# A change to a kernel

A Trainium2 kernel in raw Bass. Each change is traced through the code before it is run; then its result is given, and at the end why.

## The inputs

From the reference program:

~~~python
kernel_name = 'mk_xattn_seq_d2_seqx_r8_c1c2a3'
~~~

The reference program's inputs, by name, type and shape:

~~~text
x: float32 [128, 64, 160]
ctx_2048: float32 [128, 64, 256]
L0_xattn_Wq: float32 [160, 160]
L0_xattn_Wk: float32 [160, 256]
L0_xattn_Wv: float32 [160, 256]
L0_xattn_Wk_ip: float32 [160, 256]
L0_xattn_Wv_ip: float32 [160, 256]
L0_xattn_Wo: float32 [160, 160]
L0_xattn_bo: float32 [160]
L1_xattn_a1_wq: float32 [160, 1280]
L1_xattn_a1_wk: float32 [160, 1280]
L1_xattn_a1_wv: float32 [160, 1280]
L1_xattn_a1_wo: float32 [1280, 160]
L1_xattn_a1_bo: float32 [160]
L1_xattn_a2_wq: float32 [160, 1280]
L1_xattn_a2_wk: float32 [256, 1280]
L1_xattn_a2_wv: float32 [256, 1280]
L1_xattn_a2_wo: float32 [1280, 160]
L1_xattn_a2_bo: float32 [160]
L1_xattn_ff_w1: float32 [160, 1280]
L1_xattn_ff_b1: float32 [1280]
L1_xattn_ff_w2: float32 [640, 160]
L1_xattn_ff_b2: float32 [160]
L1_xattn_ln1_g: float32 [160]
L1_xattn_ln1_b: float32 [160]
L1_xattn_ln2_g: float32 [160]
L1_xattn_ln2_b: float32 [160]
L1_xattn_ln3_g: float32 [160]
L1_xattn_ln3_b: float32 [160]
~~~

## The kernel

This version passes the check below. Parts that the changes do not touch are left out, as marked.

~~~python
from contextlib import ExitStack
import numpy as np
from concourse import mybir
import concourse.bass as bass
F32 = mybir.dt.float32
F32R = mybir.dt.float32r
ALU = mybir.AluOpType
ACT = mybir.ActivationFunctionType
AX = mybir.AxisListType
P = 128
SEQS, SEQ, DIM, CTX = 128, 64, 160, 256
TOKENS = SEQS * SEQ
TILES = 4
GROUP = TILES * P
GROUPS = TOKENS // GROUP
REM = DIM - P
# ... lines 17 to 19 left out
UNITS = 10
# ... lines 21 to 24 left out
def back(g, u, n):
    return (g, u - n) if u >= n else (g - 1, u - n + UNITS)
def real(g):
    return not (isinstance(g, int) and g < 0)
# ... lines 29 to 35 left out
class Loads:
    def __init__(self, nc):
        self.staged = [nc.alloc_semaphore(f"w_staged{i}") for i in range(2)]
        self.rounded = nc.alloc_semaphore("w_rounded")
        self.split = nc.alloc_semaphore("w_split")
        self.loaded = nc.alloc_semaphore("w_loaded")
        self.arrivals, self.jobs, self.plain = [0, 0], 0, 0
def split_weights(nc, tag, loads, jobs, plain):
    with ExitStack() as ctx:
        width = max(w for _, w, _, _ in jobs)
        stage = [ctx.enter_context(nc.sbuf_tensor(f"{tag}_stage{i}", [P, width], F32)) for i in range(2)]
        before, arrived = loads.jobs, []
        for n, (_, _, _, lo) in enumerate(jobs):
# ... lines 49 to 65 left out
        def _(pool):
            for tile, source in plain:
                pool.dma_start(tile, source).then_inc(loads.loaded, 16)
            pool.wait_ge(loads.loaded, loads.plain)
        @block.scalar
        def _(act):
            for n, (source, w, hi, lo) in enumerate(jobs):
                act.wait_ge(loads.staged[n % 2], arrived[n])
                act.activation(hi, stage[n % 2][:, 0:w], ACT.Copy).then_inc(loads.rounded, 1)
        @block.vector
        def _(dve):
            for n, (source, w, hi, lo) in enumerate(jobs):
                dve.wait_ge(loads.rounded, before + n + 1)
                if lo is None:
                    for r in (REM, 3 * REM):
                        part = dve.tensor_tensor(hi[r:r + REM, :], stage[n % 2][r:r + REM, 0:w],
                                                 hi[r:r + REM, :].bitcast(F32), ALU.subtract)
                else:
                    part = dve.tensor_tensor(lo, stage[n % 2][:, 0:w], hi.bitcast(F32), ALU.subtract)
                part.then_inc(loads.split, 1)
def row(v):
    return v.rearrange("(a n) -> a n", a=1).broadcast_to([P, v.shape[0]])
class Softmax:
    def __init__(self, nc, ctx, tag):
        def sem(name):
            return nc.alloc_semaphore(f"{tag}_{name}")
        def sb(name, shape):
            return ctx.enter_context(nc.sbuf_tensor(f"{tag}_{name}", shape, F32))
        def pb(name):
            return ctx.enter_context(nc.psum_tensor(f"{tag}_{name}", [P, 512], F32))
        self.scores = [pb(f"scores{i}") for i in range(2)]
        self.turned = [pb(f"turned{i}") for i in range(2)]
        self.out = pb("out")
        self.y = pb("y")
        self.proj = [pb(f"proj{i}") for i in range(2)]
# ... lines 101 to 107 left out
        self.probT = [sb(f"probT{i}", [P, BLOCKS, P]) for i in range(2)]
# ... lines 109 to 118 left out
        self.copied_b = sem("copied_b")
        self.valued = sem("valued")
# ... lines 121 to 126 left out
    def maximum_and_shift(self, dve, g, u):
        r, s = u % 2, self.scores[u % 2][:].rearrange("p (k j) -> p k j", j=64)
        g2, u2 = back(g, u, 2)
        dve.wait_ge(self.scored, g * UNITS + u + 1)
        if real(g2):
# ... lines 132 to 134 left out
        if real(g2):
            dve.wait_ge(self.normed, g2 * UNITS + u2 + 1)
        dve.tensor_tensor(self.e[r][:], s, self.top[:, r, :].unsqueeze(2).broadcast_to([P, BLOCKS, 64]),
                          ALU.subtract).then_inc(self.shifted, 1)
    def sum_and_invert(self, dve, g, u):
        r = u % 2
        g2, u2 = back(g, u, 2)
        dve.wait_ge(self.exped, g * UNITS + u + 1)
        dve.tensor_reduce(self.total[:, r, :], self.e[r][:], axis=AX.X, op=ALU.add).then_inc(self.summed, 1)
        dve.wait_ge(self.summed, g * UNITS + u + 1)
        dve.reciprocal(self.inverse[:, r, :], self.total[:, r, :]).then_inc(self.inverted, 1)
        dve.wait_ge(self.inverted, g * UNITS + u + 1)
        if real(g2):
            dve.wait_ge(self.normed, g2 * UNITS + u2 + 1)
        dve.tensor_tensor(self.factor[:, r, :, :], self.inverse[:, r, :].unsqueeze(2).broadcast_to([P, BLOCKS, 2]),
                          self.own[:].unsqueeze(1).broadcast_to([P, BLOCKS, 2]), ALU.mult).then_inc(self.factored, 1)
    def copy_b(self, dve, g, u):
        g2, u2 = back(g, u, 2)
        dve.wait_ge(self.transposed, 2 * (g * UNITS + u) + 2)
        if real(g2):
            dve.wait_ge(self.valued, g2 * UNITS + u2 + 1)
        dve.tensor_copy(self.probT[u % 2][:, 4:8, :], self.turned[1][:].rearrange("p (k i) -> p k i", i=P))\
           .then_inc(self.copied_b, 1)
    def exponential(self, act, g, u, scale):
        act.wait_ge(self.shifted, g * UNITS + u + 1)
        act.activation(self.e[u % 2][:], self.e[u % 2][:], ACT.Exp, scale=scale).then_inc(self.exped, 1)
    def copy_a(self, act, g, u):
        g2, u2 = back(g, u, 2)
        act.wait_ge(self.transposed, 2 * (g * UNITS + u) + 1)
        if real(g2):
# ... lines 165 to 170 stand in the diff
        pool.wait_ge(self.factored, g * UNITS + u + 1)
        if real(g2):
            pool.wait_ge(self.transposed, 2 * (g2 * UNITS + u2 + 1))
        pool.tensor_tensor(self.prob[r][:].rearrange("p k (b j) -> p k b j", b=2),
                           self.e[r][:].unsqueeze(2).broadcast_to([P, BLOCKS, 2, 64]),
                           self.factor[:, r, :, :].unsqueeze(3).broadcast_to([P, BLOCKS, 2, 64]),
                           ALU.mult).then_inc(self.normed, 1)
    def transpose(self, pe, identity, g, u):
        pe.wait_ge(self.normed, g * UNITS + u + 1)
        g1, u1 = back(g, u, 1)
        for half, copied in enumerate((self.copied_a, self.copied_b)):
            if real(g1):
                pe.wait_ge(copied, g1 * UNITS + u1 + 1)
            for k in range(4):
                last = pe.transpose(self.turned[half][:, k * P:(k + 1) * P],
                                    self.prob[u % 2][:, 4 * half + k, :], identity[:])
            last.then_inc(self.transposed, 1)
class Norm:
    def __init__(self, nc, ctx, tag):
        def sem(name):
            return nc.alloc_semaphore(f"{tag}_{name}")
        def sb(name, shape, dt=F32):
            return ctx.enter_context(nc.sbuf_tensor(f"{tag}_{name}", shape, dt))
        self.x = sb("x", [P, TILES, DIM])
        self.xr = sb("xr", [P, TILES, DIM])
        self.xo = sb("xo", [P, TILES, DIM])
        self.hat = sb("hat", [P, TILES, DIM])
# ... lines 198 to 203 left out
        self.ahead = sb("ahead", [P, 1])
        self.gain, self.shift, self.bias = sb("gain", [P, DIM]), sb("shift", [P, DIM]), sb("bias", [P, DIM])
        self.hi = sb("hi", [P, 2, GROUP], F32R)
        self.lo = sb("lo", [P, GROUP], F32R)
        self.arrived = sem("arrived")
        self.again = sem("again")
        self.stored = sem("stored")
# ... lines 211 to 218 left out
        self.turned = sem("turned")
        self.rounded = sem("rounded")
        self.split = sem("split")
        self.resid = sem("resid")
        self.multiplied = sem("multiplied")
        self.added = sem("added")
# ... lines 225 to 232 left out
    def load_again(self, sp, x_in, g):
        if real(g - 1):
            sp.wait_ge(self.added, TILES * g)
        sp.dma_start(self.xr[:], x_in[g]).then_inc(self.again, 16)
    def store(self, sp, x_out, g):
        sp.wait_ge(self.added, TILES * (g + 1))
        sp.dma_start(x_out[g], self.xo[:]).then_inc(self.stored, 16)
# ... lines 240 to 249 left out
    def inverse_root(self, pool, g):
# ... lines 251 to 253 left out
        pool.tensor_tensor(self.rstd[:], self.mv[:, :, 1], self.eps[:], ALU.add).then_inc(self.veps, 1)
        pool.wait_ge(self.veps, g + 1)
        pool.tensor_tensor(self.rstd[:], self.rstd[:], self.power[:], ALU.pow).then_inc(self.root, 1)
    def normalise(self, dve, g, t):
# ... lines 258 to 262 left out
        dve.tensor_scalar(self.hat[:, t, :], self.x[:, t, :], self.mv[:, t, 0:1], self.rstd[:, t:t + 1],
                          ALU.subtract, ALU.mult).then_inc(self.hatted, 1)
# ... lines 265 to 278 left out
    def transpose(self, pe, identity, banks, g, part):
        pe.wait_ge(self.ready, 2 * g + 2)
        for t in range(TILES):
            last = pe.transpose(banks[part][:, t * P:(t + 1) * P], self.n[:, t, part * P:(part + 1) * P], identity[:])
        last.then_inc(self.turned, 1)
    def round_hi(self, act, banks, g, part):
        act.wait_ge(self.turned, 2 * g + part + 1)
        act.activation(self.hi[:, part, :], banks[part][:], ACT.Copy).then_inc(self.rounded, 1)
    def rest_lo(self, dve, banks, g, part):
        dve.wait_ge(self.rounded, 2 * g + part + 1)
        if part == 0:
            dve.tensor_tensor(self.lo[:], banks[0][:], self.hi[:, 0, :].bitcast(F32), ALU.subtract)\
               .then_inc(self.split, 1)
        else:
            dve.tensor_tensor(self.hi[64:P, 1, :], banks[1][64:P, :], self.hi[64:P, 1, :].bitcast(F32),
                              ALU.subtract).then_inc(self.split, 1)
# ... lines 295 to 298 left out
    def add(self, dve, bank, g, t):
        dve.wait_ge(self.multiplied, TILES * g + t + 1)
        if t == 0:
            dve.wait_ge(self.resid, g + 1)
            if real(g - 1):
                dve.wait_ge(self.stored, 16 * g)
        dve.tensor_tensor(self.xo[:, t, :], bank[:, 0:DIM], self.xr[:, t, :], ALU.add).then_inc(self.added, 1)
def attention(nc, tag, loads, x_dram, ctx_dram, out_dram, identity, wq, wk, wv, wo, bo, gain, shift):
# ... lines 307 to 309 left out
    with ExitStack() as ctx:
        def sem(name):
            return nc.alloc_semaphore(f"{tag}_{name}")
        def sb(name, shape, dt=F32):
            return ctx.enter_context(nc.sbuf_tensor(f"{tag}_{name}", shape, dt))
        q_hi, q_lo, q_rem = (sb(f"wq_{n}", [P, INNER], F32R) for n in ("hi", "lo", "rem"))
# ... lines 316 to 322 left out
            k_hi, k_lo, k_rem = (sb(f"wk_{n}", [P, INNER], F32R) for n in ("hi", "lo", "rem"))
            v_hi, v_lo, v_rem = (sb(f"wv_{n}", [P, INNER], F32R) for n in ("hi", "lo", "rem"))
            for w, hi, lo, rem in ((wk, k_hi, k_lo, k_rem), (wv, v_hi, v_lo, v_rem)):
                jobs += [(w[0:P, :], INNER, hi[:], lo[:]), (w[P:DIM, :], INNER, rem[:], None)]
        wo_sb = sb("wo", [P, UNITS, DIM])
# ... lines 328 to 331 left out
        sm = Softmax(nc, ctx, tag + "_sm")
        queries = [sb(f"queries{i}", [P, GROUP]) for i in range(2)]
        keys = [sb(f"keys{i}", [P, BLOCKS, P]) for i in range(2)]
        values = sb("values", [P, TILES, INNER])
        outs = sb("outs", [P, UNITS, GROUP])
        q_out = sem("q_out")
        k_out = sem("k_out")
        v_out = sem("v_out")
# ... lines 340 to 342 left out
        v_in = sem("v_in")
        o_in = sem("o_in")
        zeros = sem("zeros")
        if cross:
            c_x = sb("c_x", [P, TILES, CTX])
            c_hi, c_lo = sb("c_hi", [P, 2, GROUP], F32R), sb("c_lo", [P, 2, GROUP], F32R)
            ctx_in = ctx_dram.rearrange("(g t p) c -> g p t c", t=TILES, p=P)
            c_arrived = sem("c_arrived")
# ... lines 351 to 359 left out
        def _(sp):
# ... lines 361 to 364 left out
            def body(g, front, tail, ahead):
                if isinstance(g, int) and g == 0:
                    ln.load(sp, x_in, 0)
                    if cross:
                        load_ctx(0)
                if ahead:
                    ln.load(sp, x_in, g + 1)
                    if cross:
                        load_ctx(g + 1)
                if tail:
                    ln.store(sp, x_out, g - 1)
                if front:
                    ln.load_again(sp, x_in, g)
# ... lines 378 to 380 left out
        def _(pool):
# ... lines 382 to 384 left out
            def body(g, front, tail, ahead):
                if isinstance(g, int) and g == 0:
                    ln.inverse_root(pool, 0)
                    ln.affine(pool, 0)
                for s in range(UNITS):
                    u1 = s - 1
                    if u1 < 0 and tail:
                        sm.normalise(pool, g - 1, UNITS - 1)
                    elif u1 >= 0 and front:
                        sm.normalise(pool, g, u1)
                    if s == 2 and tail:
                        ln.residual(pool, g - 1)
                    if s == 6 and ahead:
                        ln.inverse_root(pool, g + 1)
                    if s == 8 and ahead:
                        ln.affine(pool, g + 1)
# ... lines 401 to 506 left out
        def _(pe):
# ... lines 508 to 535 left out
            def project_values(g, s):
                pe.wait_ge(q_in, g * UNITS + s + 1)
                for i, (t, c0, n) in enumerate(v_slots[s]):
# ... lines 539 to 546 left out
                    for k, (w, moving) in enumerate(parts):
                        last = pe.matmul(sm.proj[s % 2][:, i * n:(i + 1) * n], w, moving,
                                         start=k == 0, stop=k == len(parts) - 1)
                last.then_inc(v_out, 1)
            def score(g, u):
# ... lines 552 to 557 left out
                for t in range(TILES):
                    for b in range(2):
                        seq = 2 * t + b
                        last = pe.matmul(sm.scores[u % 2][b * 64:(b + 1) * 64, t * P:(t + 1) * P],
# ... lines 562 to 564 left out
            def times_values(g, u):
# ... lines 566 to 571 left out
                for t in range(TILES):
                    for h in range(2):
                        head = 2 * u + h
                        last = pe.matmul(sm.out[h * 64:(h + 1) * 64, t * P:(t + 1) * P],
# ... lines 576 to 578 left out
            def project_out(g, t):
                pe.wait_ge(o_in, g * UNITS + UNITS)
                if t > 0:
                    pe.wait_ge(ln.added, TILES * g + t)
                elif real(g - 2):
                    pe.wait_ge(ln.added, TILES * g)
                for u in range(UNITS):
                    last = pe.matmul(sm.y[:, 0:DIM], outs[:, u, t * P:(t + 1) * P], wo_sb[:, u, :],
                                     start=u == 0, stop=u == UNITS - 1)
                last.then_inc(ln.multiplied, 1)
            def turn(g, part):
                if real(g - 1):
                    if part == 0:
                        pe.wait_ge(k_in_a, g * UNITS)
                        pe.wait_ge(k_in_b, g * UNITS)
                    else:
                        pe.wait_ge(v_in, g * UNITS)
                ln.transpose(pe, identity, sm.proj, g, part)
            def turn_context(g, c):
# ... lines 598 to 602 left out
                for t in range(TILES):
                    last = pe.transpose(c_bank[c][:, t * P:(t + 1) * P], c_x[:, t, c * P:(c + 1) * P], identity[:])
                last.then_inc(c_turned, 1)
            def body(g, front, tail, ahead):
# ... lines 607 to 644 left out
def feed_forward(nc, tag, loads, x_dram, out_dram, identity, w1, b1, w2, b2, gain, shift):
    x_in = x_dram.rearrange("(g t p) c -> g p t c", t=TILES, p=P)
    x_out = out_dram.rearrange("(g t p) c -> g p t c", t=TILES, p=P)
    with ExitStack() as ctx:
        def sem(name):
            return nc.alloc_semaphore(f"{tag}_{name}")
        def sb(name, shape, dt=F32):
            return ctx.enter_context(nc.sbuf_tensor(f"{tag}_{name}", shape, dt))
        def pb(name):
            return ctx.enter_context(nc.psum_tensor(f"{tag}_{name}", [P, 512], F32))
        w_hi, w_lo, w_rem = (sb(f"w1_{n}", [P, 2 * FF], F32R) for n in ("hi", "lo", "rem"))
# ... lines 656 to 672 left out
        def _(sp):
            def body(g, front, tail, ahead):
                if isinstance(g, int) and g == 0:
                    ln.load(sp, x_in, 0)
                if ahead:
                    ln.load(sp, x_in, g + 1)
                if tail:
                    ln.store(sp, x_out, g - 1)
                if front:
                    ln.load_again(sp, x_in, g)
# ... lines 683 to 685 left out
        def _(pool):
            ln.constants(pool)
            def body(g, front, tail, ahead):
                if isinstance(g, int) and g == 0:
                    ln.inverse_root(pool, 0)
                    ln.affine(pool, 0)
                if ahead:
                    ln.inverse_root(pool, g + 1)
                if front:
                    ln.residual(pool, g)
                if ahead:
                    ln.affine(pool, g + 1)
# ... lines 698 to 701 left out
        def _(act):
            def body(g, front, tail, ahead):
                if front:
                    for part in range(2):
                        ln.round_hi(act, banks, g, part)
                    for j in range(FF_CHUNKS):
                        g2, j2 = chunk_back(g, j, 2) if j >= 2 else (g - 1, FF_CHUNKS - 1)
                        act.wait_ge(g_out, g * FF_CHUNKS + j + 1)
                        if real(g2):
                            act.wait_ge(gated, g2 * FF_CHUNKS + j2 + 1)
                        act.activation(gate[j % 2][:], psg[j % 2][:], ACT.Gelu,
                                       bias=b1_sb[:, FF_CHUNKS + j:FF_CHUNKS + j + 1]).then_inc(gelued, 1)
            over_groups(act, body)
        @block.vector
        def _(dve):
            def body(g, front, tail, ahead):
# ... lines 718 to 728 left out
                for j in range(FF_CHUNKS):
                    if front:
                        dve.wait_ge(gelued, g * FF_CHUNKS + j + 1)
                        dve.wait_ge(a_out, g * FF_CHUNKS + j + 1)
                        dve.scalar_tensor_tensor(hidden[:, j, :], psa[j % 2][:], b1_sb[:, j:j + 1], gate[j % 2][:],
                                                 ALU.add, ALU.mult).then_inc(gated, 1)
# ... lines 735 to 742 left out
        def _(pe):
            def body(g, front, tail, ahead):
                if front:
                    if real(g - 1):
                        pe.wait_ge(ln.split, 2 * g)
                    for part in range(2):
                        ln.transpose(pe, identity, banks, g, part)
                if tail:
                    pe.wait_ge(gated, g * FF_CHUNKS)
                    for t in range(TILES):
                        if t >= 2:
                            pe.wait_ge(ln.added, TILES * (g - 1) + t - 1)
                        elif not isinstance(g, int) or g > 1:
                            pe.wait_ge(ln.added, TILES * (g - 1))
                        for j in range(FF_CHUNKS):
                            last = pe.matmul(psy[t % 2][:, 0:DIM], hidden[:, j, t * P:(t + 1) * P], w2_sb[:, j, :],
                                             start=j == 0, stop=j == FF_CHUNKS - 1)
                        last.then_inc(ln.multiplied, 1)
                if front:
                    pe.wait_ge(ln.split, 2 * g + 2)
                    for j in range(FF_CHUNKS):
                        g2, j2 = (g, j - 2) if j >= 2 else (g - 1, FF_CHUNKS - 1)
                        for bank, c, done in ((psg[j % 2], FF_CHUNKS + j, g_out), (psa[j % 2], j, a_out)):
                            if real(g2):
                                pe.wait_ge(gated, g2 * FF_CHUNKS + j2 + 1)
                            cols = slice(c * P, (c + 1) * P)
                            parts = [(w_hi, ln.hi[:, 0, :]), (w_lo, ln.hi[:, 0, :]), (w_hi, ln.lo[:]),
                                     (w_rem, ln.hi[:, 1, :])]
                            for n, (w, moving) in enumerate(parts):
                                last = pe.matmul(bank[:], w[:, cols], moving, start=n == 0, stop=n == len(parts) - 1)
                            last.then_inc(done, 1)
            over_groups(pe, body)
def ip_attention(nc, tag, loads, x_dram, ctx_dram, out_dram, identity, mask, wq, wk, wv, wo, bo):
    quads, pair = 5, 2 * P
    x_in = x_dram.rearrange("(g t p) c -> g p t c", t=TILES, p=P)
    ctx_in = ctx_dram.rearrange("(g t p) c -> g p t c", t=TILES, p=P)
    x_out = out_dram.rearrange("(g t p) c -> g p t c", t=TILES, p=P)
    with ExitStack() as ctx:
        def sem(name):
            return nc.alloc_semaphore(f"{tag}_{name}")
        def sb(name, shape, dt=F32):
            return ctx.enter_context(nc.sbuf_tensor(f"{tag}_{name}", shape, dt))
        q_hi, q_lo, q_rem = (sb(f"wq_{n}", [P, 2 * P], F32R) for n in ("hi", "lo", "rem"))
# ... lines 786 to 792 stand in the diff
        split_weights(nc, tag, loads, jobs, [
            (wv_sb[:], wv.rearrange("(c p) n -> p c n", p=P)), (wo_sb[:], wo.rearrange("(c p) n -> p c n", p=P)),
            (mask_sb[:], mask), (bias[:], row(bo))])
        sm = Softmax(nc, ctx, tag + "_sm")
        x = sb("x", [P, TILES, DIM])
        xn = sb("xn", [P, TILES, 2 * P])
        xr = sb("xr", [P, TILES, DIM])
        xo = sb("xo", [P, TILES, DIM])
        hi, lo = sb("hi", [P, 2, GROUP], F32R), sb("lo", [P, GROUP], F32R)
        c_x = sb("c_x", [P, TILES, CTX])
        c_t = sb("c_t", [P, 2, GROUP])
        c_hi, c_lo = sb("c_hi", [P, 2, GROUP], F32R), sb("c_lo", [P, 2, GROUP], F32R)
# ... lines 805 to 807 left out
        values = sb("values", [P, TILES, HEADS, 32])
        outs = sb("outs", [P, 2, GROUP])
        arrived, again, stored, c_arrived = sem("arrived"), sem("again"), sem("stored"), sem("c_arrived")
        spread = sem("spread")
        turned = sem("turned")
        rounded = sem("rounded")
        split = sem("split")
        c_kept = sem("c_kept")
        q_out, q_in = sem("q_out"), sem("q_in")
        k_out, k_in = sem("k_out"), sem("k_in")
        v_out, v_in = sem("v_out"), sem("v_in")
        masked = sem("masked")
        zeros = sem("zeros")
        o_in = sem("o_in")
        resid = sem("resid")
        multiplied, added = sem("multiplied"), sem("added")
        block = ctx.enter_context(nc.Block())
        @block.sync
        def _(sp):
            def load(g):
                if real(g - 1):
                    sp.wait_ge(spread, 2 * g)
                sp.dma_start(x[:], x_in[g]).then_inc(arrived, 16)
                if real(g - 1):
                    sp.wait_ge(turned, 4 * g)
                sp.dma_start(c_x[:], ctx_in[g]).then_inc(c_arrived, 16)
            def body(g, front, tail, ahead):
                if isinstance(g, int) and g == 0:
                    load(0)
                if ahead:
                    load(g + 1)
                if tail:
                    sp.wait_ge(added, TILES * g)
                    sp.dma_start(x_out[g - 1], xo[:]).then_inc(stored, 16)
                if front:
                    if real(g - 1):
                        sp.wait_ge(added, TILES * g)
                    sp.dma_start(xr[:], x_in[g]).then_inc(again, 16)
            over_groups(sp, body)
            sp.wait_ge(stored, 16 * GROUPS)
# ... lines 848 to 854 stand in the diff
                        sm.normalise(pool, *back(g, s, 1))
                    if s == 2 and tail:
                        pool.wait_ge(again, 16 * g)
                        pool.tensor_tensor(xr[:], xr[:], bias[:].unsqueeze(1).broadcast_to([P, TILES, DIM]),
                                           ALU.add).then_inc(resid, 1)
            over_groups(pool, body)
        @block.scalar
        def _(act):
            def spread_x(g):
                act.wait_ge(arrived, 16 * (g + 1))
                if real(g - 1):
                    act.wait_ge(turned, 4 * (g - 1) + 2)
# ... lines 867 to 890 stand in the diff
                            if real(g - 1):
                                act.wait_ge(sm.scored, g * UNITS)
                            act.activation(queries[:, c, :], sm.proj[c][:], ACT.Copy).then_inc(q_in, 1)
                        for c in range(2):
                            act.wait_ge(k_out, 2 * g + c + 1)
# ... lines 896 to 913 stand in the diff
            sm.constants(dve)
            def diagonal_keys(g, u):
                tp, q = divmod(u, quads)
                g2, u2 = back(g, u, 2)
                if u == 0:
                    dve.wait_ge(k_in, 2 * g + 2)
                if real(g2):
# ... lines 921 to 992 stand in the diff
                    pe.wait_ge(split, 4 * g + 3 + c)
                    parts = [(q_hi, hi[:, 0, :]), (q_lo, hi[:, 0, :]), (q_hi, lo[:]), (q_rem, hi[:, 1, :])]
                    for n, (w, moving) in enumerate(parts):
                        last = pe.matmul(sm.proj[c][:], w[:, cols], moving, start=n == 0, stop=n == len(parts) - 1)
                    last.then_inc(q_out, 1)
                for c in range(2):
                    cols = slice(c * P, (c + 1) * P)
                    pe.wait_ge(q_in, 2 * g + c + 1)
                    parts = [(w[:, k, cols], m[:, k, :]) for w, m in ((k_hi, c_hi), (k_lo, c_hi), (k_hi, c_lo))
                             for k in range(2)]
                    for n, (w, moving) in enumerate(parts):
                        last = pe.matmul(sm.proj[c][:], w, moving, start=n == 0, stop=n == len(parts) - 1)
                    last.then_inc(k_out, 1)
            def project_values(g):
                for tp in range(2):
                    pe.wait_ge(k_in, 2 * g + tp + 1)
                    for i in range(2):
                        t = 2 * tp + i
                        for c in range(2):
                            last = pe.matmul(sm.proj[tp][:, i * DIM:(i + 1) * DIM], c_t[:, c, t * P:(t + 1) * P],
                                             wv_sb[:, c, :], start=c == 0, stop=c == 1)
                    last.then_inc(v_out, 1)
            def score(g, u):
                tp, q = divmod(u, quads)
                g2, u2 = back(g, u, 2)
                pe.wait_ge(q_in, 2 * g + 2)
                pe.wait_ge(masked, g * UNITS + u + 1)
                if real(g2):
                    pe.wait_ge(sm.shifted, g2 * UNITS + u2 + 1)
                for i in range(2):
                    for b in range(2):
                        first = (2 * tp + i) * P + b * 64
                        last = pe.matmul(sm.scores[u % 2][b * 64:(b + 1) * 64, i * 256:(i + 1) * 256],
                                         queries[:, q // 4, first:first + 64],
                                         diagonal[u % 2][:, 2 * i + b, :, :], start=True, stop=True)
                last.then_inc(sm.scored, 1)
            def times_values(g, u):
                tp, q = divmod(u, quads)
                pe.wait_ge(sm.copied_a, g * UNITS + u + 1)
                pe.wait_ge(sm.copied_b, g * UNITS + u + 1)
# ... lines 1033 to 1073 stand in the diff
        identity = ctx.enter_context(nc.sbuf_tensor("identity_sb", [P, P], F32))
        ready = nc.alloc_semaphore("identity_ready")
        loads = Loads(nc)
        x1, x2, x3 = (nc.dram_tensor(f"x{n}", [TOKENS, DIM], F32).ap() for n in (1, 2, 3))
        with nc.Block() as block:
            @block.sync
            def _(sp):
                sp.dma_start(identity[:], a["identity"]).then_inc(ready, 16)
                sp.wait_ge(ready, 16)
        ip_attention(nc, "ip", loads, a["x"], a["ctx"], x1, identity, a["mask"],
                     a["ip_wq"], a["ip_wk"], a["ip_wv"], a["ip_wo"], a["ip_bo"])
        attention(nc, "self", loads, x1, None, x2, identity, a["a1_wq"], a["a1_wk"], a["a1_wv"], a["a1_wo"], a["a1_bo"],
                  a["ln1_g"], a["ln1_b"])
        attention(nc, "cross", loads, x2, a["ctx"], x3, identity, a["a2_wq"], a["a2_wk"], a["a2_wv"], a["a2_wo"], a["a2_bo"],
                  a["ln2_g"], a["ln2_b"])
        feed_forward(nc, "ff", loads, x3, out, identity, a["ff_w1"], a["ff_b1"], a["ff_w2"], a["ff_b2"],
                     a["ln3_g"], a["ln3_b"])
def layout(inputs):
    def padded(w, rows, cols):
        out = np.zeros((rows, cols), w.dtype)
        out[:w.shape[0], :w.shape[1]] = w
        return out
    get = {k: np.asarray(v) for k, v in inputs.items()}
    a = {"x": get["x"].reshape(TOKENS, DIM), "ctx": get["ctx_2048"].reshape(TOKENS, CTX)}
# ... lines 1098 to 1112 stand in the diff
    from concourse.bass_utils import run_bass_kernel_spmd
    nc = bacc.Bacc("TRN2", target_bir_lowering=False, num_devices=1)
    arrays = {f"in_{k}": v for k, v in layout(inputs).items()}
    a = {k[3:]: nc.dram_tensor(k, v.shape, mybir.dt.from_np(v.dtype), kind="ExternalInput").ap()
         for k, v in arrays.items()}
    out = nc.dram_tensor("out", [TOKENS, DIM], F32, kind="ExternalOutput").ap()
    build(nc, a, out)
    got = run_bass_kernel_spmd(nc, [arrays], core_ids=[0])
    return got.results[0]["out"].reshape(SEQS, SEQ, DIM)
~~~

## The check

Each version is built for the chip and then run in the instruction-level simulator with its race detector on. The run must end, and the outputs must be finite and agree with the reference within bounds. A version can fail by a data race, a semaphore race, a deadlock, NaN or inf, wrong values, a read of memory that it has not written, or a refusal by the build. The simulator fills memory that was never written with NaN and refuses most reads of bytes that still belong to an earlier tile.

## Change 1, to the kernel above

~~~diff
--- before.py
+++ after.py
@@ -165,6 +165,11 @@
             act.wait_ge(self.valued, g2 * UNITS + u2 + 1)
         act.activation(self.probT[u % 2][:, 0:4, :], self.turned[0][:].rearrange("p (k i) -> p k i", i=P),
                        ACT.Copy).then_inc(self.copied_a, 1)
+    def copy_both(self, act, g, u):
+        self.copy_a(act, g, u)
+        act.wait_ge(self.transposed, 2 * (g * UNITS + u) + 2)
+        act.activation(self.probT[u % 2][:, 4:8, :], self.turned[1][:].rearrange("p (k i) -> p k i", i=P),
+                       ACT.Copy).then_inc(self.copied_b, 1)
     def normalise(self, pool, g, u):
         r = u % 2
         g2, u2 = back(g, u, 2)
@@ -786,7 +791,7 @@
         k_hi, k_lo = sb("wk_hi", [P, 2, 2 * P], F32R), sb("wk_lo", [P, 2, 2 * P], F32R)
         wv_sb = sb("wv", [P, 2, DIM])
         wo_sb = sb("wo", [P, 2, DIM])
-        mask_sb = sb("mask", [P, 4, 4])
+        mask_sb = sb("mask", [P, quads, 4])
         bias = sb("bias", [P, DIM])
         jobs = [(wq[0:P, :], 2 * P, q_hi[:], q_lo[:]), (wq[P:DIM, :], 2 * P, q_rem[:], None)] \
             + [(wk[c * P:(c + 1) * P, :], 2 * P, k_hi[:, c, :], k_lo[:, c, :]) for c in range(2)]
@@ -848,7 +853,6 @@
         @block.gpsimd
         def _(pool):
             pool.memset(values[:], 0.0).then_inc(zeros, 1)
-            pool.memset(outs[:], 0.0).then_inc(zeros, 1)
             def body(g, front, tail, ahead):
                 for s in range(UNITS):
                     if front if s >= 1 else tail:
@@ -867,24 +871,21 @@
                 act.activation(xn[:, :, 0:P], x[:, :, 0:P], ACT.Copy).then_inc(spread, 1)
                 act.activation(xn[:, :, P:2 * P].rearrange("p t (c r) -> p t c r", c=COPIES),
                                  x[:, :, P:DIM].unsqueeze(2).broadcast_to([P, TILES, COPIES, REM]), ACT.Copy).then_inc(spread, 1)
+            def round_hi(g, part):
+                act.wait_ge(turned, 4 * g + part + 1)
+                if part < 2:
+                    act.activation(hi[:, part, :], sm.proj[part][:], ACT.Copy).then_inc(rounded, 1)
+                else:
+                    act.activation(c_hi[:, part - 2, :], sm.proj[part - 2][:], ACT.Copy).then_inc(rounded, 1)
+                    act.activation(c_t[:, part - 2, :], sm.proj[part - 2][:], ACT.Copy).then_inc(c_kept, 1)
             def body(g, front, tail, ahead):
                 if isinstance(g, int) and g == 0:
                     spread_x(0)
+                    for part in range(4):
+                        round_hi(0, part)
                 for s in range(UNITS):
                     if s == 5 and ahead:
                         spread_x(g + 1)
-                    if s == 0 and front:
-                        for part in range(2):
-                            act.wait_ge(turned, 4 * g + part + 1)
-                            act.activation(hi[:, part, :], sm.proj[part][:], ACT.Copy).then_inc(rounded, 1)
-                        for c in range(2):
-                            act.wait_ge(turned, 4 * g + 2 + c + 1)
-                            act.activation(c_hi[:, c, :], sm.proj[c][:], ACT.Copy).then_inc(rounded, 1)
-                            act.activation(c_t[:, c, :], sm.proj[c][:], ACT.Copy).then_inc(c_kept, 1)
-                    if front if s >= 3 else tail:
-                        sm.copy_a(act, *back(g, s, 3))
-                    if front if s >= 1 else tail:
-                        sm.exponential(act, *back(g, s, 1), 8 ** -0.5)
                     if s == 0 and front:
                         for c in range(2):
                             act.wait_ge(q_out, 2 * g + c + 1)
@@ -896,18 +897,21 @@
                             if real(g - 1):
                                 act.wait_ge(masked, g * UNITS)
                             act.activation(keys[:, c, :], sm.proj[c][:], ACT.Copy).then_inc(k_in, 1)
+                    if front if s >= 3 else tail:
+                        sm.copy_both(act, *back(g, s, 3))
+                    if s in (8, 9) and ahead:
+                        round_hi(g + 1, 2 * (s - 8))
+                        round_hi(g + 1, 2 * (s - 8) + 1)
+                    if front if s >= 1 else tail:
+                        sm.exponential(act, *back(g, s, 1), 8 ** -0.5)
                     for at, there, tp in ((8, front, 0), (3, tail, 1)):
                         if s == at and there:
                             go = g if tp == 0 else g - 1
                             act.wait_ge(sm.valued, go * UNITS + 5 * tp + 5)
-                            if isinstance(g, int) and g == 0:
-                                act.wait_ge(zeros, 2)
                             if tp == 0 and real(g - 1):
                                 act.wait_ge(multiplied, TILES * g)
-                            toks = slice(tp * pair, (tp + 1) * pair)
-                            act.activation(outs[:, 0, toks], sm.out[:, 0:pair], ACT.Copy).then_inc(o_in, 1)
-                            act.activation(outs[0:REM, 1, toks], sm.out[0:REM, pair:2 * pair], ACT.Copy)\
-                               .then_inc(o_in, 1)
+                            act.activation(outs[:, :, tp * pair:(tp + 1) * pair],
+                                           sm.out[:].rearrange("p (c n) -> p c n", c=2), ACT.Copy).then_inc(o_in, 1)
             over_groups(act, body)
         @block.vector
         def _(dve):
@@ -921,72 +925,79 @@
                     dve.wait_ge(sm.scored, g2 * UNITS + u2 + 1)
                 seqs = keys[:, q // 4, tp * pair:(tp + 1) * pair].rearrange("p (b j) -> p b j", j=64)
                 dve.tensor_tensor(diagonal[u % 2][:], seqs.unsqueeze(2).broadcast_to([P, 4, 4, 64]),
-                                  mask_sb[:, q % 4, :].unsqueeze(1).unsqueeze(3).broadcast_to([P, 4, 4, 64]),
+                                  mask_sb[:, q, :].unsqueeze(1).unsqueeze(3).broadcast_to([P, 4, 4, 64]),
                                   ALU.mult).then_inc(masked, 1)
-            def body(g, front, tail, ahead):
+            def rest_lo(g, part):
+                dve.wait_ge(rounded, 4 * g + part + 1)
+                if part == 0:
+                    dve.tensor_tensor(lo[:], sm.proj[0][:], hi[:, 0, :].bitcast(F32), ALU.subtract).then_inc(split, 1)
+                elif part == 1:
+                    dve.tensor_tensor(hi[64:P, 1, :], sm.proj[1][64:P, :], hi[64:P, 1, :].bitcast(F32),
+                                      ALU.subtract).then_inc(split, 1)
+                else:
+                    dve.wait_ge(c_kept, 2 * g + part - 1)
+                    dve.tensor_tensor(c_lo[:, part - 2, :], sm.proj[part - 2][:],
+                                      c_hi[:, part - 2, :].bitcast(F32), ALU.subtract).then_inc(split, 1)
+            def values_in(g, tp):
+                dve.wait_ge(v_out, 2 * g + tp + 1)
+                if isinstance(g, int) and g == 0:
+                    dve.wait_ge(zeros, 1)
+                else:
+                    dve.wait_ge(sm.valued, g * UNITS)
+                for h in range(4):
+                    last = dve.tensor_copy(
+                        values[:, 2 * tp:2 * tp + 2, h::4, 8 * h:8 * h + 8],
+                        sm.proj[tp][:, 0:2 * DIM].rearrange("p (t q h d) -> p t q h d", t=2, h=4, d=8)[:, :, :, h, :])
+                    last.then_inc(v_in, 1)
+            def add(g, t):
+                dve.wait_ge(multiplied, TILES * g + t + 1)
+                if t == 0:
+                    dve.wait_ge(resid, g + 1)
+                    if real(g - 1):
+                        dve.wait_ge(stored, 16 * g)
+                dve.tensor_tensor(xo[:, t, :], sm.y[:, 0:DIM], xr[:, t, :], ALU.add).then_inc(added, 1)
+            def body(g, front, tail, ahead):
+                if isinstance(g, int) and g == 0:
+                    for part in range(4):
+                        rest_lo(0, part)
                 for s in range(UNITS):
-                    if s == 0 and front:
-                        for part in range(4):
-                            dve.wait_ge(rounded, 4 * g + part + 1)
-                            if part == 0:
-                                dve.tensor_tensor(lo[:], sm.proj[0][:], hi[:, 0, :].bitcast(F32), ALU.subtract)\
-                                   .then_inc(split, 1)
-                            elif part == 1:
-                                dve.tensor_tensor(hi[64:P, 1, :], sm.proj[1][64:P, :], hi[64:P, 1, :].bitcast(F32),
-                                                  ALU.subtract).then_inc(split, 1)
-                            else:
-                                dve.wait_ge(c_kept, 2 * g + part - 1)
-                                dve.tensor_tensor(c_lo[:, part - 2, :], sm.proj[part - 2][:],
-                                                  c_hi[:, part - 2, :].bitcast(F32), ALU.subtract).then_inc(split, 1)
                     if s == 0 and tail:
                         sm.maximum_and_shift(dve, g - 1, UNITS - 1)
+                    if s in (4, 5) and tail:
+                        add(g - 1, 2 * (s - 4))
+                    if s == 0 and tail:
+                        sm.sum_and_invert(dve, g - 1, UNITS - 1)
                     if front:
                         diagonal_keys(g, s)
-                    if front and s >= 1:
+                    if s in (4, 5) and tail:
+                        add(g - 1, 2 * (s - 4) + 1)
+                    if s in (8, 9) and ahead:
+                        rest_lo(g + 1, 2 * (s - 8))
+                        rest_lo(g + 1, 2 * (s - 8) + 1)
+                    if s >= 1 and front:
                         sm.maximum_and_shift(dve, g, s - 1)
-                    if front if s >= 3 else tail:
-                        sm.copy_b(dve, *back(g, s, 3))
                     if s == 3 and front:
-                        for tp in range(2):
-                            dve.wait_ge(v_out, 2 * g + tp + 1)
-                            if isinstance(g, int) and g == 0:
-                                dve.wait_ge(zeros, 2)
-                            else:
-                                dve.wait_ge(sm.valued, g * UNITS)
-                            for h in range(4):
-                                last = dve.tensor_copy(
-                                    values[:, 2 * tp:2 * tp + 2, h::4, 8 * h:8 * h + 8],
-                                    sm.proj[tp][:, 0:2 * DIM].rearrange("p (t q h d) -> p t q h d", t=2, h=4, d=8)
-                                    [:, :, :, h, :])
-                                last.then_inc(v_in, 1)
-                    if s == 4 and tail:
-                        for t in range(TILES):
-                            dve.wait_ge(multiplied, TILES * (g - 1) + t + 1)
-                            if t == 0:
-                                dve.wait_ge(resid, g)
-                                if not isinstance(g, int) or g > 1:
-                                    dve.wait_ge(stored, 16 * (g - 1))
-                            dve.tensor_tensor(xo[:, t, :], sm.y[:, 0:DIM], xr[:, t, :], ALU.add).then_inc(added, 1)
-                    if front if s >= 1 else tail:
-                        sm.sum_and_invert(dve, *back(g, s, 1))
+                        values_in(g, 0)
+                        values_in(g, 1)
+                    if s >= 1 and front:
+                        sm.sum_and_invert(dve, g, s - 1)
             over_groups(dve, body)
         @block.tensor
         def _(pe):
-            def turn(g):
-                for part in range(4):
-                    bank = sm.proj[part % 2]
-                    if part < 2:
-                        pe.wait_ge(spread, 2 * g + 2)
-                        if real(g - 1):
-                            pe.wait_ge(v_in, 8 * g)
-                    else:
-                        pe.wait_ge(c_arrived, 16 * (g + 1))
-                        pe.wait_ge(split, 4 * g + part - 1)
-                    for t in range(TILES):
-                        cols = slice((part % 2) * P, (part % 2 + 1) * P)
-                        source = xn[:, t, cols] if part < 2 else c_x[:, t, cols]
-                        last = pe.transpose(bank[:, t * P:(t + 1) * P], source, identity[:])
-                    last.then_inc(turned, 1)
+            def turn(g, part):
+                bank = sm.proj[part % 2]
+                if part < 2:
+                    pe.wait_ge(spread, 2 * g + 2)
+                    if real(g - 1):
+                        pe.wait_ge(v_in, 8 * g)
+                else:
+                    pe.wait_ge(c_arrived, 16 * (g + 1))
+                    pe.wait_ge(split, 4 * g + part - 1)
+                for t in range(TILES):
+                    cols = slice((part % 2) * P, (part % 2 + 1) * P)
+                    source = xn[:, t, cols] if part < 2 else c_x[:, t, cols]
+                    last = pe.transpose(bank[:, t * P:(t + 1) * P], source, identity[:])
+                last.then_inc(turned, 1)
             def project_queries_and_keys(g):
                 for c in range(2):
                     cols = slice(c * P, (c + 1) * P)
@@ -1033,41 +1044,47 @@
                 if u == 0:
                     pe.wait_ge(v_in, 8 * (g + 1))
                 if q == 0 and (tp == 1 or real(g - 1)):
-                    pe.wait_ge(o_in, 4 * g + 2 * tp)
-                rows, col = (slice(32 * q, 32 * q + 32), 0) if q < 4 else (slice(0, 32), pair)
+                    pe.wait_ge(o_in, 2 * g + tp)
+                col = 0 if q < 4 else pair
                 for i in range(2):
                     for h in range(4):
-                        last = pe.matmul(sm.out[rows, col + i * P:col + (i + 1) * P],
-                                         values[:, 2 * tp + i, 4 * q + h, :], sm.probT[u % 2][:, 4 * i + h, :],
-                                         start=h == 0, stop=h == 3)
+                        head = 4 * h + q if q < 4 else 16 + h
+                        last = pe.matmul(sm.out[32 * h:32 * h + 32, col + i * P:col + (i + 1) * P],
+                                         values[:, 2 * tp + i, head, :], sm.probT[u % 2][:, 4 * i + h, :],
+                                         start=q in (0, 4) and i == 0, stop=q >= 3, skip_group_check=True)
                 last.then_inc(sm.valued, 1)
-            def project_out(g):
-                pe.wait_ge(o_in, 4 * g + 4)
-                for t in range(TILES):
-                    if t > 0 or real(g - 1):
-                        pe.wait_ge(added, TILES * g + t)
-                    for c in range(2):
-                        last = pe.matmul(sm.y[:, 0:DIM], outs[:, c, t * P:(t + 1) * P], wo_sb[:, c, :],
-                                         start=c == 0, stop=c == 1)
-                    last.then_inc(multiplied, 1)
-            def body(g, front, tail, ahead):
+            def project_out(g, t):
+                pe.wait_ge(o_in, 2 * g + 2)
+                if t > 0 or real(g - 1):
+                    pe.wait_ge(added, TILES * g + t)
+                for c in range(2):
+                    last = pe.matmul(sm.y[:, 0:DIM], outs[:, c, t * P:(t + 1) * P], wo_sb[:, c, :],
+                                     start=c == 0, stop=c == 1)
+                last.then_inc(multiplied, 1)
+            def body(g, front, tail, ahead):
+                if isinstance(g, int) and g == 0:
+                    for part in range(4):
+                        turn(0, part)
                 for s in range(UNITS):
-                    if s == 0 and front:
-                        turn(g)
                     if s == 0 and tail:
                         score(g - 1, UNITS - 1)
+                    if s == 0 and front:
+                        project_queries_and_keys(g)
                     if front if s >= 3 else tail:
                         sm.transpose(pe, identity, *back(g, s, 3))
+                    if s in (8, 9) and ahead:
+                        turn(g + 1, 2 * (s - 8))
+                        turn(g + 1, 2 * (s - 8) + 1)
+                    if s in (4, 5) and tail:
+                        project_out(g - 1, 2 * (s - 4))
                     if front if s >= 4 else tail:
                         times_values(*back(g, s, 4))
-                    if s == 0 and front:
-                        project_queries_and_keys(g)
+                    if s in (4, 5) and tail:
+                        project_out(g - 1, 2 * (s - 4) + 1)
                     if s >= 1 and front:
                         score(g, s - 1)
                     if s == 3 and front:
                         project_values(g)
-                    if s == 4 and tail:
-                        project_out(g - 1)
             over_groups(pe, body)
 def build(nc, a, out):
     with ExitStack() as ctx:
@@ -1098,15 +1115,18 @@
     a["ip_wq"] = padded(get["L0_xattn_Wq"].T, DIM, 2 * P)
     a["ip_wk"] = padded(get["L0_xattn_Wk"].T, CTX, 2 * P)
     a["ip_wv"] = get["L0_xattn_Wv"].T
-    a["ip_wo"] = padded(get["L0_xattn_Wo"].T, 2 * P, DIM)
+    wo = get["L0_xattn_Wo"].T
+    a["ip_wo"] = padded(wo[:P], 2 * P, DIM)
+    for h in range(4):
+        a["ip_wo"][P + 40 * h:P + 40 * h + 8] = wo[P + 8 * h:P + 8 * h + 8]
     a["ip_bo"] = get["L0_xattn_bo"]
     for n in ("a1_wq", "a1_wk", "a1_wv", "a1_wo", "a1_bo", "a2_wq", "a2_wk", "a2_wv", "a2_wo", "a2_bo",
               "ff_w1", "ff_w2", "ff_b2", "ln1_g", "ln1_b", "ln2_g", "ln2_b", "ln3_g", "ln3_b"):
         a[n] = get["L1_xattn_" + n]
     a["ff_b1"] = get["L1_xattn_ff_b1"].reshape(2 * FF_CHUNKS, P).T
     a["identity"] = np.eye(P, dtype=np.float32)
-    heads = np.arange(P)[:, None] // 8 == np.arange(16)[None, :]
-    a["mask"] = heads.reshape(P, 4, 4).astype(np.float32)
+    head = np.stack([4 * np.arange(4) + q for q in range(4)] + [np.arange(4)])
+    a["mask"] = (np.arange(P)[:, None, None] // 8 == head).astype(np.float32)
     return {k: np.ascontiguousarray(v) for k, v in a.items()}
 def kernel(**inputs):
     import concourse.bacc as bacc
~~~

### Trace

1. Hunks in order.
 - `copy_both` is new: ACT copies `turned[0]` and `turned[1]` to `probT`, incrementing `copied_a` and `copied_b`.
 - `mask_sb` grows from [P,4,4] to [P,5,4].
 - The Pool memset of `outs` goes, so `zeros` reaches 1.
 - ACT: `round_hi(g, part)` runs one group ahead at s=8,9. Query and key copies precede `copy_both`. `outs` is evacuated in one activation, so `o_in` rises 2 per group.
 - DVE: the mask index is `q`; `rest_lo` moves to s=8,9, `add` is split over s=4,5, and `copy_b` is dropped.
 - PE: `turn` moves per part to s=8,9; `times_values` gets new heads, rows and start flags; `project_out` runs per tile at s=4,5.
 - Host: `ip_wo` and `mask` are permuted.

2. Head mapping. `head = 4 * h + q if q < 4 else 16 + h`. The mask rows are `4*arange(4)+q` for q<4 and `arange(4)` for q=4, where `keys[:, q // 4]` is chunk 1, local heads 0..3. So block h of unit q is head 4h+q, or 16+h. The comparison [P,1,1] against [5,4] gives [P,5,4], the tile's shape.
 `values_in` puts head n at columns 8*(n%4) (`h::4, 8 * h:8 * h + 8`). Head 4h+q sits at 8q; in output rows 32h.. it lands on 32h+8q = 8*(4h+q), the natural row. Head 16+h sits at 8h, landing on row 40h. Host: `a["ip_wo"][P + 40 * h:P + 40 * h + 8] = wo[P + 8 * h:...]`; the last is 248:256, in range. The mapping agrees.

3. Does the accumulation in `sm.out` survive? `start=q in (0, 4) and i == 0`. The Trainium skill's PSUM page says a first matmul clears bits, not data, over the bank on the quadrants written. At q=0, i=0 each h starts its own quadrant 32h; columns 0:128 are overwritten. At q=0, i=1 the bits at 128:256 are clear, so it overwrites. q=1,2,3 add, with zeros in the other heads' columns thanks to the `values` memset. At q=4, i=0 the bits are cleared again, columns 256:384 overwritten; i=1 overwrites 384:512. Columns 0:256 keep their sums, and nothing adds to them before evacuation. Every row and column of the bank is written, so the full-bank read sees no unwritten byte. K is 128 throughout, so no two row tiles meet. `skip_group_check=True` covers the open group; its other uses, if any, are in lines left out.

4. `o_in` and `outs`. ACT increments at s=8 (tp=0, value 2g+1) and at s=3 of body g+1 (value 2g+2). PE waits `2 * g + tp` at q==0: for g=1, tp=0 it needs 2, both halves of group 0; tp=1 needs 3. `project_out` waits 2g+2. For overwriting, tp=0 waits `multiplied >= 4g`, all of project_out(g-1); tp=1 follows on ACT. Is the old zero fill still needed? The activation writes `outs[:, :, ...]` on all 128 partitions and both chunks, so no. DVE now waits `zeros` 1, matching the single memset.

5. proj banks with the early turn. `turn(g+1,0)` and `turn(g+1,1)` at s=8 wait `v_in >= 8(g+1)`. `last.then_inc(v_in, 1)` is inside the h loop: 4 per tp, 8 per group, so both banks are read out. Part 2 waits split 4(g+1)+1 and part 3 waits 4(g+1)+2, after `rest_lo` 0 and 1. In parts 2,3 DVE waits `c_kept` at 2g+1 or 2g+2, so ACT's two reads of the bank end before DVE reads it. Projection waits `split >= 4g+3+c`. No bank meets two engines.

6. Could early rounding overwrite `hi`, `lo`, `c_hi`, `c_lo`, `c_t` while group g uses them? Their PE readers are project_queries_and_keys(g) at s=0 and project_values(g) at s=3. ACT writes after `turned` 4(g+1)+part+1, set by a PE transpose later in the queue; the TensorE page says matmuls complete in program order. DVE follows through `rounded`. Closed. `queries` is rewritten after `scored >= g*UNITS`, and score(g-1,9) is queued before the projection. `xn` is protected by `turned >= 4g+2` in spread_x(g+1), and `c_x` by `turned >= 4(g+1)` in load(g+1).

7. Deadlock at s=0 of a middle body: PE score(g-1,9) needs mask 9 (DVE, previous s=9), then projects; ACT answers with `q_in`, PE with `k_out`, ACT with `k_in`. PE transpose(g-1,7) needs factor 7 (DVE s=8), then ACT copies 7 and does exp 9, whose shift needs score 9 and `normed` of unit 7. DVE sum 9 follows, then diagonal_keys(g,0) with `k_in` present. No cycle.

8. s=8: PE transposes (g,5), turns parts 0,1 (spread done at s=5), runs times_values(g,4) and score(g,7). ACT copies 5, rounds 0,1. DVE does diagonal 8, `rest_lo` 0,1, then shift 7 once score 7 is in; ACT then does exp 7 and evacuates at valued 10g+5. s=9: PE transposes 6, turns 2,3 (split from s=8), and times_values(g,5) waits `o_in` 2g+1 from s=8. It drains.

9. s=4: project_out(g-1,0) needs `o_in` 2g from ACT s=3, whose valued 10g came from PE at s=3. DVE add(g-1,0) waits `resid` g, from Pool s=2. PE's next tile waits `added` 4(g-1)+1, given before DVE's diagonal 4. Tiles 1, 2, 3 repeat this. The store waits 4g. For the last group, with front false, copies finish at s=2, values at s=3, adds at s=5. Group 0 runs turn, round and rest as a prologue in matching part order.

10. `copy_both`: the second activation follows `copy_a`'s `valued` wait on the same queue, so probT half 4:8 is free too. ACT may read PSUM and write SBUF. `copied_b` has one producer here, as the DVE `copy_b` call is removed. PE waits on `copied_b` of unit u-1 before refilling `turned[1]`.

11. No fault was found. The riskiest access is the new accumulation over q in `sm.out`, closed by `start=q in (0, 4) and i == 0` with one start per quadrant before the i=1 writes. Next is the early turn, closed by `pe.wait_ge(v_in, 8 * g)`. What remains open is the unseen `over_groups` and the check's view of the group flag. A pass is forecast.

Verdict before the run: it passes the check (chance of passing: 88 in 100).

### Result

The version passed the check.

## Why change 1 passed

A near version deadlocked:

~~~text
DeadlockException: Deadlock detected!
simulate(): machine quiescent with 19 timeline(s) still parked — deadlock:
  core 0 I-1032: parked on SemWait { wait: SyncWait { sync_type: semaphore, id: 125, ant_name: Some("ip_rounded"), wait_mode: sem_ge_imm, wait_value: Some(5), wait_reg: None }, receive_overhead_ns: 7 }
  core 0 I-134: parked on SemWait { wait: SyncWait { sync_type: semaphore, id: 124, ant_name: Some("ip_turned"), wait_mode: sem_ge_imm, wait_value: Some(8), wait_reg: None }, receive_overhead_ns: 0 }
[cut]
~~~

From that version to this one:

~~~diff
--- before.py
+++ after.py
@@ -900,9 +900,9 @@
                     if front if s >= 3 else tail:
                         sm.copy_both(act, *back(g, s, 3))
-                    if front if s >= 1 else tail:
-                        sm.exponential(act, *back(g, s, 1), 8 ** -0.5)
                     if s in (8, 9) and ahead:
                         round_hi(g + 1, 2 * (s - 8))
                         round_hi(g + 1, 2 * (s - 8) + 1)
+                    if front if s >= 1 else tail:
+                        sm.exponential(act, *back(g, s, 1), 8 ** -0.5)
                     for at, there, tp in ((8, front, 0), (3, tail, 1)):
                         if s == at and there:
~~~

The fragile spot is the order on ACT and DVE at s=8 and s=9. At s=8, DVE runs `rest_lo(g + 1, 2 * (s - 8))` and its neighbour, which wait on `rounded`, and only then `sm.maximum_and_shift(dve, g, s - 1)` for unit 7. ACT's `exponential` for unit 7 waits on `shifted` from that call. ACT must therefore issue `round_hi(g + 1, 2 * (s - 8))` before `sm.exponential`, and the passing version does.

The near version put the exponential first. ACT then waits for DVE's shift 7, while DVE waits in `rest_lo(1, 0)` for `rounded` at 4*1+0+1 = 5, the increment queued behind that exponential. The message's `ip_rounded` wait of 5 matches this. The `ip_turned` wait of 8 is likely the sync queue's `load(2)`, at 4*2, a consequence: part 2 of the turn needs `split` 5, so `turned` cannot pass 6.

The rule comes from the code's waits and in-order issue on each queue; the Trainium skill calls the ScalarE and VectorE queues strict FIFO. In the passing order, rounding needs only the turn, whose PE waits are already met, so the loop is open. s=9 has the same shape with parts 2 and 3 and unit 8.

On a chip. No chip run of this version is shown, and a pass in the simulator leaves that open.

The trace in hindsight. Step 8 decided it: it puts "rounds 0,1" before "exp 7" on ACT and "`rest_lo` 0,1, then shift 7" on DVE, the order that the near version broke. It does not say that swapping the ACT pair would close a cycle, and step 11 ranks the accumulation in `sm.out` and the `v_in` wait as riskier. 

The result settles step 11's doubts for this run: the left-out `over_groups` and `skip_group_check=True` did not break it. Step 3's zero-region reading is borne out in the simulator only.

To carry over. When work for the next group is moved into a loop that two in-order engines share, compare the order of each producer and consumer pair on both queues: here `round_hi` must precede `exponential` on ACT because `rest_lo` precedes `maximum_and_shift` on DVE.
